# Reordering the hidden-layer matmul accumulation for the first edge group of each later step in the fast path's PE program

A Trainium2 kernel in raw Bass, reviewed for correctness before it was run.

## The reference

~~~python
import numpy as np
import jax
import jax.numpy as jnp
def _softmax(x, axis=-1):
    return jax.nn.softmax(x, axis=axis)
def _gelu(x):
    return jax.nn.gelu(x, approximate=True)
def _silu(x):
    return jax.nn.silu(x)
def _sigmoid(x):
    return jax.nn.sigmoid(x)
def _layernorm(x, axis=-1, eps=1e-05):
    m = jnp.mean(x, axis=axis, keepdims=True)
    v = jnp.var(x, axis=axis, keepdims=True)
    return (x - m) / jnp.sqrt(v + eps)
def _scatter_add(tgt, idx, src, axis=0):
    return tgt.at[idx].add(src)
def _segment_sum(src, seg, n):
    return jax.ops.segment_sum(src, seg, n)
kernel_name = 'mk_gnn_resnorm_d1_gnn_r32_07449a'
def setup_inputs(seed: int=0):
    np.random.seed(seed)
    _w = jnp.asarray
    def _rec_inputs():
        import jax
        import jax.numpy as jnp
        _gk = jax.random.key(seed)
        x = -0.0003713 + 1 * jax.random.normal(jax.random.fold_in(_gk, 1), (3125, 128), jnp.float32)
        src = jax.random.randint(jax.random.fold_in(_gk, 2), (50000,), 0, 3125, jnp.int32)
        dst = jnp.minimum((3125 * jax.random.uniform(jax.random.fold_in(_gk, 3), (50000,)) ** 2.0).astype(jnp.int32), 99999)
        _o = jnp.argsort(dst, stable=True)
        src = src[_o]
        dst = dst[_o]
        edge_attr_4 = 0.000669165 + 0.999965 * jax.random.normal(jax.random.fold_in(_gk, 11), (50000, 4), jnp.float32)
        return (x, src, dst, edge_attr_4)
    x, src, dst, edge_attr_4 = _rec_inputs()
    def _L0_gnn_setup():
        import jax, jax.numpy as jnp
        import numpy as np
        N_NODES = 3125
        N_EDGES = 18750
        D = 128
        H = 256
        RAW = 4
        STEPS = 4
        EPS = 1e-05
        def _swish(v):
            return v * jax.nn.sigmoid(v)
        def _layernorm(v, g, b):
            m = jnp.mean(v, axis=-1, keepdims=True)
            var = jnp.var(v, axis=-1, keepdims=True)
            return (v - m) * jax.lax.rsqrt(var + EPS) * g + b
        key = jax.random.key(seed)
        ks = jax.random.split(key, 16)
        def w(k, shape, fan_in):
            return jax.random.normal(k, shape, dtype=jnp.float32) / np.sqrt(fan_in)
        x = jax.random.normal(ks[0], (N_NODES, D), dtype=jnp.float32)
        edge_index = jax.random.randint(ks[1], (2, N_EDGES), 0, N_NODES, dtype=jnp.int32)
        edge_attr_raw = jax.random.normal(ks[2], (N_EDGES, RAW), dtype=jnp.float32)
        return {'x': x, 'edge_index': edge_index, 'edge_attr_raw': edge_attr_raw, 'enc_W': w(ks[3], (RAW, D), RAW), 'enc_b': jnp.zeros((D,), jnp.float32), 'eW1': w(ks[4], (3 * D, H), 3 * D), 'eb1': jnp.zeros((H,), jnp.float32), 'eW2': w(ks[5], (H, D), H), 'eb2': jnp.zeros((D,), jnp.float32), 'eg': jnp.ones((D,), jnp.float32), 'ebeta': jnp.zeros((D,), jnp.float32), 'nW1': w(ks[6], (2 * D, H), 2 * D), 'nb1': jnp.zeros((H,), jnp.float32), 'nW2': w(ks[7], (H, D), H), 'nb2': jnp.zeros((D,), jnp.float32), 'ng': jnp.ones((D,), jnp.float32), 'nbeta': jnp.zeros((D,), jnp.float32)}
    _L0_gnn_all = _L0_gnn_setup()
    _L0_gnn_in = {k: v for k, v in _L0_gnn_all.items() if k in ('enc_W', 'enc_b', 'eW1', 'eb1', 'eW2', 'eb2', 'eg', 'ebeta', 'nW1', 'nb1', 'nW2', 'nb2', 'ng', 'nbeta')}
    del _L0_gnn_all
    return {'x': x, 'src': src, 'dst': dst, 'edge_attr_4': edge_attr_4, 'L0_gnn_enc_W': _L0_gnn_in['enc_W'], 'L0_gnn_enc_b': _L0_gnn_in['enc_b'], 'L0_gnn_eW1': _L0_gnn_in['eW1'], 'L0_gnn_eb1': _L0_gnn_in['eb1'], 'L0_gnn_eW2': _L0_gnn_in['eW2'], 'L0_gnn_eb2': _L0_gnn_in['eb2'], 'L0_gnn_eg': _L0_gnn_in['eg'], 'L0_gnn_ebeta': _L0_gnn_in['ebeta'], 'L0_gnn_nW1': _L0_gnn_in['nW1'], 'L0_gnn_nb1': _L0_gnn_in['nb1'], 'L0_gnn_nW2': _L0_gnn_in['nW2'], 'L0_gnn_nb2': _L0_gnn_in['nb2'], 'L0_gnn_ng': _L0_gnn_in['ng'], 'L0_gnn_nbeta': _L0_gnn_in['nbeta']}
def reference(x, src, dst, edge_attr_4, L0_gnn_enc_W, L0_gnn_enc_b, L0_gnn_eW1, L0_gnn_eb1, L0_gnn_eW2, L0_gnn_eb2, L0_gnn_eg, L0_gnn_ebeta, L0_gnn_nW1, L0_gnn_nb1, L0_gnn_nW2, L0_gnn_nb2, L0_gnn_ng, L0_gnn_nbeta):
    import jax
    import jax.numpy as jnp
    def _L0_gnn_ref(x, edge_index, edge_attr_raw, enc_W, enc_b, eW1, eb1, eW2, eb2, eg, ebeta, nW1, nb1, nW2, nb2, ng, nbeta):
        import jax, jax.numpy as jnp
        import numpy as np
        N_NODES = 3125
        N_EDGES = 18750
        D = 128
        H = 256
        RAW = 4
        STEPS = 4
        EPS = 1e-05
        def _swish(v):
            return v * jax.nn.sigmoid(v)
        def _layernorm(v, g, b):
            m = jnp.mean(v, axis=-1, keepdims=True)
            var = jnp.var(v, axis=-1, keepdims=True)
            return (v - m) * jax.lax.rsqrt(var + EPS) * g + b
        src = edge_index[0]
        dst = edge_index[1]
        edge_attr = _swish(edge_attr_raw @ enc_W + enc_b)
        for _ in range(STEPS):
            e_in = jnp.concatenate([edge_attr, x[src], x[dst]], axis=-1)
            e_upd = _layernorm(_swish(e_in @ eW1 + eb1) @ eW2 + eb2, eg, ebeta)
            edge_attr = edge_attr + e_upd
            agg = jax.ops.segment_sum(edge_attr, dst, num_segments=N_NODES)
            n_in = jnp.concatenate([x, agg], axis=-1)
            x = x + _layernorm(_swish(n_in @ nW1 + nb1) @ nW2 + nb2, ng, nbeta)
        return x
    edge_index = jnp.stack([src, dst])
    x = _layernorm(x + _L0_gnn_ref(x, edge_index, edge_attr_4, L0_gnn_enc_W, L0_gnn_enc_b, L0_gnn_eW1, L0_gnn_eb1, L0_gnn_eW2, L0_gnn_eb2, L0_gnn_eg, L0_gnn_ebeta, L0_gnn_nW1, L0_gnn_nb1, L0_gnn_nW2, L0_gnn_nb2, L0_gnn_ng, L0_gnn_nbeta), axis=-1)
    return x
_drawn_inputs = setup_inputs
def setup_inputs(seed=0):
    import zlib
    import numpy as np
    out = dict(_drawn_inputs(seed))
    spreads = {'L0_gnn_enc_b': (0.0, 0.1),
     'L0_gnn_eb1': (0.0, 0.1),
     'L0_gnn_eb2': (0.0, 0.1),
     'L0_gnn_eg': (1.0, 0.2),
     'L0_gnn_ebeta': (0.0, 0.1),
     'L0_gnn_nb1': (0.0, 0.738),
     'L0_gnn_nb2': (0.0, 0.487),
     'L0_gnn_ng': (1.0, 0.2),
     'L0_gnn_nbeta': (0.0, 0.1)}
    factors = {}
    for name, (base, spread) in spreads.items():
        noise = np.random.default_rng([zlib.crc32(name.encode()), seed]).standard_normal(out[name].shape)
        drawn = base * np.exp(spread * noise) if base else spread * noise
        out[name] = jnp.asarray(drawn.astype(out[name].dtype))
    for name, factor in factors.items():
        out[name] = (out[name] * factor).astype(out[name].dtype)
    return out
~~~

## The kernel before

This version passed the check below.

Parts that the change does not touch are left out, as marked.

~~~python
from contextlib import ExitStack
import concourse.bass as bass
from concourse import mybir
F32, F16, F8, I32 = mybir.dt.float32, mybir.dt.float16, mybir.dt.float8e4, mybir.dt.int32
ALU = mybir.AluOpType
ACT = mybir.ActivationFunctionType
AX = mybir.AxisListType
ds = bass.ds
P = 128
N, E = 3125, 50000
D, H, RAW, STEPS, EPS = 128, 256, 4, 4, 1e-5
TPG = 4
GE = TPG * P
G1 = -(-E // GE)
NT = -(-N // P)
NPAD = NT * P
G2 = (E + NT * (GE - 1)) // GE
G2 += G2 % 2
LAST = E - (G1 - 1) * GE
CH = 5
NCH = NT // CH
CW = CH * P
EP, EC = 125, 400
R = 4
R8 = 8
RE = 8
HOLD = 2
R12 = 12
LAG = 4
KA = 3 * RAW + 2
AW = RAW * E // EP
EVEN = 16
PARTS = ((0, EP // EVEN * EVEN), (EP // EVEN * EVEN, EP))
WHOLE = (G1 - 1) // EVEN * EVEN
EARLY = 4
SHIFTS = (16, 24, 32, 40, 48)
HALF_N = P // 2
HALF_E = GE // 2
SORT = 15616
SCRATCH = SORT + GE * 12
ARENA = SCRATCH + 6400
RSQRT_SEED = float(0x5F3759DF)
ROOT_C0, ROOT_C1, ROOT_C2 = 1.87661616, -1.25213599, 0.37552002
NEWTON_OPS = 9
def build_program(nc, attr_t, x_in, src_in, dst_in, attr_in, enc_W, enc_b, eW1, eb1, eW2, eb2, eg, ebeta,
                  nW1, nb1, nW2, nb2, ng, nbeta, out):
    ctx = ExitStack()
    with ctx:
        def sb(name, shape, dt):
            return ctx.enter_context(nc.sbuf_tensor(name, shape, dt))
        def sem(name):
            return ctx.enter_context(nc.semaphore(name))
        def dram(name, shape, dt):
            return nc.dram_tensor(name, shape, dt, kind="Internal").ap()
# ... lines 55 to 211 left out
        psum = ctx.enter_context(nc.psum_tensor("psum", [P, 8, 512], F32))
        def ps_h(k):
            return psum[:, 2 * k:2 * k + 2, :]
        def ps_v(k):
# ... lines 216 to 228 left out
        SU = Sems("setup")
        GS = Sems("general")
        Z = Sems("init")
        ES = Sems("edge")
        ND = Sems("node")
# ... lines 234 to 297 left out
        NW = 16 * 20
        NX = 16 * (N // P // 4 + 1)
        def general_sp(sp):
# ... lines 301 to 319 left out
            group_sp(sp)
            sp.wait_ge(SU("cols"), 4)
            sp.wait_ge(SU("x"), NX)
            sp.wait_ge(SU("w"), NW)
# ... lines 324 to 421 left out
        def group_dve(dve):
# ... lines 423 to 452 left out
            dve.wait_ge(SU("groupT"), 1)
            dve.tensor_copy(rel_all[:, :, 0:G2], psum[:, 2, :].rearrange("p (t g) -> p t g", t=TPG)[:, :, 0:G2]).then_inc(SU("cols"), 1)
            dve.wait_ge(SU("groupT"), 2)
            dve.tensor_copy(idx_all[:, :, :].rearrange("p g t -> p t g"),
                            psum[:, 3, :].rearrange("p (t g) -> p t g", t=TPG)[:, :, 0:G2]).then_inc(SU("cols"), 1)
            dve.wait_ge(SU("groupT"), 3)
            dve.tensor_copy(win[0:1, 0:G2], psum[0:1, 0, 128:128 + G2]).then_inc(SU("cols"), 1)
            dve.tensor_scalar(half_win[0:1, :, 0:G2], psum[0:1, 0, 2 * P:4 * P].rearrange("a (h g) -> a h g", h=2)[:, :, 0:G2], 2.0, None, ALU.mult).then_inc(SU("cols"), 1)
        def weight_parts(dve):
            chain = SU("weights")
            n = [0]
            def done(i):
                i.then_inc(chain, 1)
                n[0] += 1
                dve.wait_ge(chain, n[0])
            def centre(w, cols):
                done(dve.tensor_reduce(cols, w, AX.X, ALU.add))
                done(dve.tensor_scalar(cols, cols, -1.0 / D, None, ALU.mult))
# ... lines 471 to 495 left out
        W_OPS = 2 + 6 + 4 + 12
# ... lines 497 to 595 left out
        class Groups:
            U = R
            def __init__(self, S, lo, hi):
                self.S, self.lo, self.hi = S, lo, hi
            def loop(self, eng, body, back, ahead):
                U = self.U
# ... lines 602 to 617 left out
        class Init:
# ... lines 619 to 669 left out
            def pe(self, pe):
# ... lines 671 to 702 left out
                def project(t):
# ... lines 704 to 710 left out
                    pe.matmul(psum[:, 7, 0:H], ones16[:, :], p_bias[:, :], start=False, stop=True,
                              skip_group_check=True).then_inc(S("tab_pq"), 1)
                pe.wait_ge(S("one"), R + 2)
                turn(self.lo)
# ... lines 715 to 776 left out
            def dve(self, dve):
                S, here, count, ring = self.S, self.here, self.count, self.ring
                def matrices_of(g):
# ... lines 780 to 785 left out
                    dve.tensor_tensor(oh0[k].rearrange("p (t n) -> p t n", t=TPG),
                                      node_iota[:, :].unsqueeze(1).to_broadcast([P, TPG, P]),
                                      rel_all[:, :, g:g + 1].to_broadcast([P, TPG, P]), ALU.is_equal, saturate=False).then_inc(S("oh"), 1)
                    dve.wait_ge(S(f"rb{k}"), ring(g))
                    dve.tensor_scalar(oht0[k], rel_b[k], part_cmp[:, :], None, ALU.is_equal, saturate=False).then_inc(S("oht"), 1)
                def add_counts(g):
                    if g not in here:
# ... lines 793 to 819 left out
                for g in range(self.lo, self.hi + 4):
# ... lines 821 to 824 left out
                    add_counts(g - 2)
        I1, I2 = Init(Z, 0, G1, True), Init(Z, G1, G2, False)
        class Edge(Groups):
            U = R8
# ... lines 829 to 831 left out
            def last_step(self, s):
                return isinstance(s, int) and s == STEPS - 1
            def ring(self, s, i, off, r=R):
                return s * len(range(off % r, self.per_step, r)) + i * (self.U // r) + off // r + 1
# ... lines 836 to 842 left out
            def rows_sem(self, off):
                return self.S(f"rows{off % R}" if self.lo == 0 else f"extra_rows{off % R}")
            def newton_base(self, s, i, off):
                return (s * (self.per_step // 2) + i * (self.U // 2) + off // 2) * NEWTON_OPS
            def sp(self, sp, s):
                S = self.S
# ... lines 849 to 888 left out
            def pool(self, pool, s):
                S = self.S
# ... lines 891 to 901 left out
            def pe_parts(self, pe, s):
                S, U = self.S, self.U
                c = lambda i, off: s * self.per_step + U * i + off + 1
                def turn(i, off):
# ... lines 906 to 909 left out
                    if self.has(i, off - 1):
                        pe.wait_ge(S("eT"), c(i, off - 1))
                    for p in range(2):
                        for t in range(TPG):
# ... lines 914 to 916 left out
                def hidden(i, off):
# ... lines 918 to 923 left out
                    fence(pe)
                    for half in range(2):
                        for p in range(2):
                            pe.matmul(ps_h(k2)[:, half, :], q_win[k][:, p * H + half * D:p * H + half * D + D], oht[k],
                                      start=p == 0, stop=False, skip_group_check=True)
                    pe.wait_ge(*self.gathered_dyn(s, i, off))
                    for t in range(TPG):
                        for half in range(2):
                            for p in range(2):
                                x = pe.matmul(ps_h(k2)[:, half, t * P:(t + 1) * P],
                                              rows[k][:, t, p * H + half * D:p * H + half * D + D], ident16[:, :],
                                              start=False, stop=False, skip_group_check=True)
                    x.then_inc(S("src"), 1)
                    pe.wait_ge(S("eT"), c(i, off))
                    for half in range(2):
                        cols = slice(half * D, (half + 1) * D)
                        for w, p in ((w1_hi, 0), (w1_hi, 1), (w1_lo, 0)):
                            x = pe.matmul(ps_h(k2)[:, half, :], w[:, cols], eT[k2][:, p, :],
                                          start=False, stop=w is w1_lo, skip_group_check=True)
                    x.then_inc(S("h"), 1)
                def output(i, off):
# ... lines 945 to 947 left out
                    if self.has(i, off - 2):
                        pe.wait_ge(S("gu"), c(i, off - 2))
                    pe.matmul(ps_v(k2), ones16[:, :], v_bias[:, :], start=True, stop=False, skip_group_check=True)
                    pe.wait_ge(S("hl"), c(i, off))
                    for t in range(TPG):
                        for half in range(2):
                            for h, w in ((hh, w2_hi), (hh, w2_lo), (hl, w2_hi)):
                                x = pe.matmul(ps_v(k2)[:, t * P:(t + 1) * P], h[k2][:, half, t * P:(t + 1) * P], w[:, half, :],
                                              start=False, stop=half == 1 and h is hl, skip_group_check=True)
                    x.then_inc(S("v"), 1)
                def node_sums(i, off):
# ... lines 959 to 966 left out
                    for t in range(TPG):
                        for p in range(2):
                            x = pe.matmul(ps_a[:, 0:P], st_out[k][:, p, t * P:(t + 1) * P], oh[k][:, t * P:(t + 1) * P],
                                          start=t == 0 and p == 0, stop=t == TPG - 1 and p == 1, skip_group_check=True)
                    x.then_inc(S("sum"), 1)
                return turn, hidden, output, node_sums
# ... lines 973 to 984 left out
            def act_parts(self, act, s):
                S, U = self.S, self.U
                c = lambda i, off: s * self.per_step + U * i + off + 1
                def silu(i, off):
# ... lines 989 to 992 left out
                    if self.has(i, off - 2):
                        act.wait_ge(S("v"), c(i, off - 2))
                    act.activation(hh[k2], ps_h(k2), ACT.Silu).then_inc(S("hh"), 1)
                    act.activation(ps_h(k2), ps_h(k2), ACT.Silu).then_inc(S("h32"), 1)
                def squares(i, off):
                    if not self.has(i, off):
# ... lines 999 to 1001 left out
                    if self.has(i, off - 2):
                        act.wait_ge(S("sq"), c(i, off - 2))
                    if off % 2 == 0 and self.has(i, off - 4):
                        act.wait_ge(S("newton"), self.newton_base(s, i, off - 4) + NEWTON_OPS)
                    for t in range(TPG):
# ... lines 1007 to 1010 left out
                def turned(i, off):
# ... lines 1012 to 1015 left out
                    if self.has(i, off - 2):
                        act.wait_ge(S("h"), c(i, off - 2))
                    act.copy(eT[k2], ps_t[:, :].rearrange("c (k e) -> c k e", k=2)).then_inc(S("eT"), 1)
                def high(i, off):
                    if not self.has(i, off):
# ... lines 1021 to 1041 left out
            def dve_slots(self, dve, s):
                S, U = self.S, self.U
                c = lambda i, off: s * self.per_step + U * i + off + 1
                def low(i, off):
# ... lines 1046 to 1050 left out
                    if self.has(i, off - 2):
                        dve.wait_ge(S("v"), c(i, off - 2))
                    dve.scalar_tensor_tensor(hl[k2], ps_h(k2), 1.0, hh[k2], ALU.mult, ALU.subtract).then_inc(S("hl"), 1)
                def gains(i, off):
                    if not self.has(i, off):
# ... lines 1056 to 1109 left out
                def slot(i, j):
                    w = window(i, j - LAG - 3)
                    low(i, j)
                    if j % 2:
# ... lines 1114 to 1124 left out
                        gains(i, j - 1)
                    else:
                        add_window(i, j - LAG - 3, w)
                        low_new(i, j - LAG - 2)
# ... lines 1129 to 1139 left out
        class Fast:
# ... lines 1141 to 1148 left out
            def loaded(self, n):
                return self.S(f"st{n % RE}"), 16 * (self.ring(n, RE) - self.before(n % RE, RE))
            def before(self, k, r):
                return len(range(k, G1, r))
# ... lines 1153 to 1163 left out
            def begin_sp(self, sp):
# ... lines 1165 to 1172 left out
                for k in range(R):
                    sp.wait_ge(Z(f"tab{k}"), 16 * len(range(k, NT, R)))
                sp.wait_ge(SU("cols"), 4)
            def encoded(self, n):
                return ps_v(n % 2) if n >= 2 else psum[:, 7, :]
            def encodes(self, pe):
                def encode(n):
# ... lines 1180 to 1188 left out
                    pe.matmul(self.encoded(n), enc14[:, :], at14[n % R][0:KA, :],
                              start=True, stop=True, skip_group_check=True).then_inc(Z("encm"), 1)
                return encode
            def begin_pe(self, pe):
# ... lines 1193 to 1201 left out
                def project(t):
# ... lines 1203 to 1205 left out
                    pe.matmul(psum[:, t % R, :], xT_all[:, t * P:(t + 1) * P], w_pq[:, :, :].rearrange("p k h -> p (k h)"),
                              start=True, stop=False, skip_group_check=True)
                    pe.matmul(psum[:, t % R, 0:H], ones16[:, :], p_bias[:, :], start=False, stop=True,
                              skip_group_check=True).then_inc(Z("tab_pq"), 1)
                encode = self.encodes(pe)
                pe.wait_ge(SU("xcopy"), 1)
# ... lines 1212 to 1214 left out
                pe.wait_ge(SU("p_bias"), 1)
                pe.wait_ge(SU("cols"), 4)
                for t in range(NT):
                    project(t)
# ... lines 1219 to 1222 left out
            def encode_acts(self, act):
# ... lines 1224 to 1230 left out
                def high(n):
                    if n >= G1:
                        return
                    act.wait_ge(Z("enc"), n + 1)
                    if n >= RE:
                        act.wait_ge(self.S("turned"), n - RE + 1)
                    act.copy(turned_in[n % RE][:, 0, :], e0f[n % 2]).then_inc(Z("hi"), 1)
                return silu, high
            def begin_act(self, act):
# ... lines 1240 to 1261 left out
            def first_matrices(self, dve):
                def matrices_of(n):
# ... lines 1264 to 1269 left out
                    dve.wait_ge(Z(f"rb{k}"), 16 * self.ring(n))
                    dve.tensor_scalar(oht[n % R12], rel_w[k], part_cmp[:, :], None, ALU.is_equal, saturate=False).then_inc(Z("oht"), 1)
                    dve.tensor_tensor(oh[n % R12].rearrange("p (t n) -> p t n", t=TPG),
                                      node_iota[:, :].unsqueeze(1).to_broadcast([P, TPG, P]),
                                      rel_all[:, :, n:n + 1].to_broadcast([P, TPG, P]), ALU.is_equal, saturate=False).then_inc(Z("oh"), 1)
                def low(n):
                    if n >= G1:
                        return
                    dve.wait_ge(Z("hi"), n + 1)
                    dve.scalar_tensor_tensor(turned_in[n % RE][:, 1, :], e0f[n % 2], 1.0, turned_in[n % RE][:, 0, :],
                                             ALU.mult, ALU.subtract).then_inc(Z("lo"), 1)
                return matrices_of, low
# ... lines 1282 to 1302 left out
            def sp(self, sp, s, node):
                S = self.S
# ... lines 1305 to 1308 left out
                def load_state(n):
                    sp.wait_ge(S("turned") if n - RE < G1 else S("new"), n - RE + 1)
                    sp.wait_ge(S(f"out{(n - G1) % R}"), 16 * self.ring(n - G1))
                    sp.dma_start(st_in[n % RE].rearrange("p k e -> p (k e)"), state[n % G1, :, :]).then_inc(S(f"st{n % RE}"), 16)
                def load_matrices(n):
                    sp.wait_ge(S("h"), n - R + 1)
                    sp.wait_ge(S("sum"), n - R12 + 1)
                    sp.dma_start(both[n % R12], matrices[n % G1, :, :]).then_inc(S(f"oh{n % R}"), 16)
                def load_rows(n):
                    k = n % R
                    if s == 0 and n >= R:
                        sp.wait_ge(S("h"), n - R + 1)
                    for h in range(2):
# ... lines 1322 to 1328 left out
                for n in range(first, first + G1 + LAG + 6):
                    if first + 3 <= n < first + G1:
                        if s:
                            load_state(n)
                            load_matrices(n)
                        elif n + 1 < G1:
                            load_inputs(n + 1)
                    if s == 0 and 3 <= n < G1 + 3:
                        store_matrices(n - 3)
                    if first <= n - LAG - 6 < first + G1 and s < STEPS - 1:
                        store(n - LAG - 6)
                    if n < first + G1:
                        load_rows(n)
                if s == 0:
                    for k in range(R):
                        sp.wait_ge(S(f"oh{k}"), 16 * self.before(k, R))
                if s < STEPS - 1:
                    for n in range(first + G1, first + G1 + 3):
                        load_state(n)
                        load_matrices(n)
                node(sp, s)
            def pool(self, pool, s):
                S = self.S
                if s:
                    for t in range(CH):
                        pool.wait_ge(ND(f"tab{t}"), 16 * NCH * s)
                else:
                    pool.wait_ge(SU("cols"), 4)
                    for k in range(R):
                        pool.wait_ge(Z(f"tab{k}"), 16 * len(range(k, NT, R)))
                for n in range(s * G1, (s + 1) * G1):
                    if n >= R:
                        pool.wait_ge(S("src"), n - R + 1)
                    for t in range(TPG):
                        if t == HOLD and n > R:
                            pool.wait_ge(S("v"), n - R)
                        pool.indirect_dma_start(
                            out=rows[n % R][:, t, :], out_offset=None, in_=p_table,
                            in_offset=bass.IndirectOffsetOnAxis(ap=idx_all[:, n % G1, t:t + 1], axis=0),
                        ).then_inc(S(f"rows{n % R}"), 16)
            def pe(self, pe, s, node):
                S = self.S
                first, last = s * G1, (s + 1) * G1 - 1
                def hidden(n):
                    k, k2 = n % R, n % 2
                    both_hot = oht[n % R12]
                    if s:
                        pe.wait_ge(S(f"oh{k}"), 16 * self.ring(n))
                    else:
                        pe.wait_ge(Z("oht"), n + 1)
                    pe.wait_ge(S(f"q{k}"), 32 * self.ring(n))
                    fence(pe)
                    for half in range(2):
                        for h in range(2):
                            pe.matmul(ps_h(k2)[:, half, h * HALF_E:(h + 1) * HALF_E],
                                      q_win[k][:, h * H + half * D:h * H + half * D + D],
                                      both_hot[:, h * HALF_E:(h + 1) * HALF_E],
                                      start=h == 0, stop=False, skip_group_check=True)
                    pe.wait_ge(*self.gathered(n))
                    for t in range(TPG):
                        for half in range(2):
                            for p in range(2):
                                x = pe.matmul(ps_h(k2)[:, half, t * P:(t + 1) * P],
                                              rows[k][:, t, p * H + half * D:p * H + half * D + D], ident16[:, :],
                                              start=False, stop=False, skip_group_check=True)
                    x.then_inc(S("src"), 1)
                    if s:
                        pe.wait_ge(S("eT"), n - G1 + 1)
                    else:
                        pe.wait_ge(Z("lo"), n + 1)
                    old = eT[k2] if s else turned_in[n % RE]
                    for half in range(2):
                        cols = slice(half * D, (half + 1) * D)
                        for w, p in ((w1_hi, 0), (w1_hi, 1), (w1_lo, 0)):
                            x = pe.matmul(ps_h(k2)[:, half, :], w[:, cols], old[:, p, :],
                                          start=False, stop=w is w1_lo, skip_group_check=True)
                    x.then_inc(S("h"), 1)
                def turn(n):
                    if not first <= n <= last or s == 0:
                        return
                    pe.wait_ge(*self.loaded(n))
                    for p in range(2):
                        for t in range(TPG):
                            m = p * TPG + t
                            x = pe.transpose(ps_t[:, m * P:(m + 1) * P], st_in[n % RE][:, p, t * P:(t + 1) * P], ident16[:, :])
                    x.then_inc(S("transposed"), 1)
                def output(n):
                    k2 = n % 2
                    if s == 0:
                        pe.wait_ge(Z("enc"), min(n + 3, G1))
                    if n >= 2:
                        pe.wait_ge(S("gu"), n - 1)
                    pe.matmul(ps_v(k2), ones16[:, :], v_bias[:, :], start=True, stop=False, skip_group_check=True)
                    pe.wait_ge(S("hl"), n + 1)
                    for t in range(TPG):
                        for half in range(2):
                            for h, w in ((hh, w2_hi), (hh, w2_lo), (hl, w2_hi)):
                                x = pe.matmul(ps_v(k2)[:, t * P:(t + 1) * P], h[k2][:, half, t * P:(t + 1) * P], w[:, half, :],
                                              start=False, stop=half == 1 and h is hl, skip_group_check=True)
                    x.then_inc(S("v"), 1)
                def turn_back(n):
                    if n < first or s:
                        return
                    if n:
                        pe.wait_ge(S("new"), n)
                    for t in range(TPG):
                        for p in range(2):
                            x = pe.matmul(ps_e[:, t * P:(t + 1) * P], turned_in[n % RE][:, p, t * P:(t + 1) * P], ident16[:, :],
                                          start=t == 0 and p == 0, stop=p == 1, skip_group_check=True)
                    x.then_inc(S("turned"), 1)
                def node_sums(n):
                    if n < first:
                        return
                    pe.wait_ge(S("el"), n + 1)
                    if n:
                        pe.wait_ge(S("added"), n)
                    if s == 0:
                        pe.wait_ge(Z("oh"), n + 1)
                    fence(pe)
                    for t in range(TPG if s == 0 else 0):
                        pe.matmul(ps_a[:, P:2 * P], ones16[:, :], oh[n % R12][:, t * P:(t + 1) * P],
                                  start=t == 0, stop=t == TPG - 1, skip_group_check=True)
                    for t in range(TPG):
                        for p in range(2):
                            x = pe.matmul(ps_a[:, 0:P], st_out[n % R][:, p, t * P:(t + 1) * P], oh[n % R12][:, t * P:(t + 1) * P],
                                          start=t == 0 and p == 0, stop=t == TPG - 1 and p == 1, skip_group_check=True)
                    x.then_inc(S("sum"), 1)
                chunk_hidden, node_output, node_tables_of = node.pe_parts(pe, s)
                def node_hidden(c):
                    if s == 0:
                        pe.wait_ge(SU("seeded"), c + 1)
                    chunk_hidden(c)
                encode = self.encodes(pe) if s == 0 else nothing
                if s:
                    pe.wait_ge(ND("plo"), NT * s)
                else:
                    pe.wait_ge(Z("tab_lo"), NT)
                    pe.wait_ge(SU("weights"), W_OPS)
# ... lines 1467 to 1504 left out
            def act(self, act, s, node):
                S = self.S
                first, last = s * G1, (s + 1) * G1 - 1
                def silu(n):
                    k2 = n % 2
                    act.wait_ge(S("h"), n + 1)
                    if n >= 2:
                        act.wait_ge(S("v"), n - 1)
                    act.activation(hh[k2], ps_h(k2), ACT.Silu).then_inc(S("hh"), 1)
                    act.activation(ps_h(k2), ps_h(k2), ACT.Silu).then_inc(S("h32"), 1)
                def squares(n):
                    k2, pair = n % 2, n // 2 % 2
                    act.wait_ge(S("v"), n + 1)
                    if n >= 2:
                        act.wait_ge(S("sq"), n - 1)
                    if n % 2 == 0 and n >= 4:
                        act.wait_ge(S("newton"), self.newton_base(n - 4) + NEWTON_OPS)
                    for t in range(TPG):
# ... lines 1523 to 1537 left out
                def turned(n):
# ... lines 1539 to 1541 left out
                    if n - 2 >= G1:
                        act.wait_ge(S("h"), n - 1)
                    act.copy(eT[n % 2], ps_t[:, :].rearrange("c (k e) -> c k e", k=2)).then_inc(S("eT"), 1)
                encode_silu, encode_high = self.encode_acts(act) if s == 0 else (nothing, nothing)
                turned(first)
                for n in range(first, last + 1):
# ... lines 1548 to 1578 left out
            def dve(self, dve, s, node):
                S = self.S
# ... lines 1581 to 1583 left out
                def low(n):
# ... lines 1585 to 1589 left out
                    if n >= 2:
                        dve.wait_ge(S("v"), n - 1)
                    dve.scalar_tensor_tensor(hl[k2], ps_h(k2), 1.0, hh[k2], ALU.mult, ALU.subtract).then_inc(S("hl"), 1)
                def gains(n):
                    if not here(n):
# ... lines 1595 to 1611 left out
                def scale(n, t):
# ... lines 1613 to 1615 left out
                    if t == 0:
                        dve.wait_ge(S("newton"), self.newton_base(n) + NEWTON_OPS)
                        dve.wait_ge(S("gu"), n + 1)
                        if s:
                            dve.wait_ge(*self.loaded(n))
                        else:
                            dve.wait_ge(S("turned"), n + 1)
                        if n >= R:
                            dve.wait_ge(S("el"), n - R + 1)
                    cols = slice(t * P, (t + 1) * P)
                    old = st_in[n % RE][:, 1, cols] if s else ps_e[:, cols]
                    x = dve.scalar_tensor_tensor(e_new[k][:, cols], gu[k][:, cols], rs[pair][:, m:m + 1], old, ALU.mult, ALU.add)
                    if t == TPG - 1 and s:
                        x.then_inc(S("scaled"), 1)
                    elif t == TPG - 1:
                        x.then_inc(S("new"), 1)
                def add_old(n):
                    if not here(n) or s == 0:
                        return
                    dve.wait_ge(S("scaled"), n - G1 + 1)
                    dve.scalar_tensor_tensor(e_new[n % R], e_new[n % R], 1.0, st_in[n % RE][:, 0, :],
                                             ALU.mult, ALU.add).then_inc(S("new"), 1)
                def low_new(n):
# ... lines 1639 to 1647 left out
                def add_window(n, w):
# ... lines 1649 to 1653 left out
                    if s == 0:
                        dve.tensor_tensor(agg_deg[:, :, ds(w, P)], agg_deg[:, :, ds(w, P)],
                                          ps_a[:, 0:2 * P].rearrange("p (k f) -> p k f", k=2), ALU.add).then_inc(S("added"), 1)
                    else:
                        dve.tensor_tensor(agg[:, ds(w, P)], agg[:, ds(w, P)], ps_a[:, 0:P], ALU.add).then_inc(S("added"), 1)
                def seed_chunk(c):
                    if s:
                        return
                    dve.wait_ge(S("added"), last + 1 if c == NCH - 1 else last - LAG - 3)
                    cols = slice(c * CW, (c + 1) * CW)
                    dve.scalar_tensor_tensor(agg[:, cols], degree[:, cols], beta_sum[:, :], agg[:, cols],
                                             ALU.mult, ALU.add).then_inc(SU("seeded"), 1)
                matrices_of, first_low = self.first_matrices(dve) if s == 0 else (nothing, nothing)
                def slot(n):
                    w = window(n - LAG - 3)
# ... lines 1669 to 1672 left out
                    if n % 2:
# ... lines 1674 to 1681 left out
                        if s:
                            add_old(n - LAG)
                        else:
                            low_new(n - LAG - 2)
                        root(n - 3, 8, 9)
                        gains(n - 1)
                    else:
                        low_new(n - LAG - 2)
                        for t in range(TPG):
# ... lines 1691 to 1694 left out
                for g in range(G1 + 4):
# ... lines 1696 to 1698 left out
                    if g in SHIFTS:
                        if s:
                            dve.wait_ge(node.S("xTp"), 2 * node.counts(s - 1, SHIFTS.index(g))[1] + 2)
                        shift(SHIFTS.index(g))
                    if g - 4 in SHIFTS and node.final:
                        add_root(SHIFTS.index(g - 4))
                update(0, nothing)
# ... lines 1706 to 1732 left out
        HALF = CW // 2
        QUARTERS = [(half, m) for half in range(2) for m in range(2)]
# ... lines 1735 to 1740 left out
        class Node:
# ... lines 1742 to 1745 left out
            def schedule(self, hidden, output, tables):
                hidden(0)
                for c in range(NCH):
                    if c + 1 < NCH:
                        hidden(c + 1)
                    output(c, lambda: tables(c - 1) if c else None)
                tables(NCH - 1)
            def pe(self, pe, s):
# ... lines 1754 to 1757 left out
            def sp(self, sp, s):
                S = self.S
# ... lines 1760 to 1781 left out
            def pe_parts(self, pe, s):
                S = self.S
                def hidden(c):
                    if not self.update:
                        return
                    a, _ = self.counts(s, c)
                    for j, (half, m) in enumerate(QUARTERS):
                        if 4 * c + j >= 2:
                            pe.wait_ge(S("act1"), 4 * a + j - 1)
                        cols = slice(c * CW + half * HALF, c * CW + (half + 1) * HALF)
                        for k, rhs in enumerate((xT_all, agg)):
                            x = pe.matmul(ps_n(c, j), nw1[:, k, m * P:(m + 1) * P], rhs[:, cols], start=k == 0, stop=k == 1)
                        x.then_inc(S("hid"), 1)
                def output(c, after):
# ... lines 1796 to 1800 left out
                    for t in range(CH):
                        pe.wait_ge(S("act1"), 4 * a + (2 if t < 2 else 4))
                        pe.matmul(ps_u(t), ones16[:, :], u_bias[:, :], start=True, stop=False, skip_group_check=True)
                        for k in range(2):
                            x = pe.matmul(ps_u(t), hN[c % 2][:, k, t * P:(t + 1) * P], nw2[:, k, :], start=False, stop=k == 1,
                                          skip_group_check=True)
                        x.then_inc(S("u"), 1)
                    after()
                def tables(c):
# ... lines 1810 to 1814 left out
                    for t in range(CH):
                        if t == CH - 1:
                            pe.wait_ge(S("xT"), 2 * b + 1)
                        elif t == 0 and c:
                            pe.wait_ge(S("xT"), 2 * b)
                        x = pe.transpose(psum[:, 3, (t % 4) * P:(t % 4 + 1) * P], x_all[:, c * CH + t, :], ident32[:, :])
                        if t >= CH - 2:
                            x.then_inc(S("xTp"), 1)
                    for t in range(CH):
                        pe.wait_ge(S("xT"), 2 * b + 1 + (t == CH - 1))
                        if t >= 3:
                            pe.wait_ge(S("plo"), CH * b + t - 2)
                        elif t < 2 and c:
                            pe.wait_ge(S("plo"), CH * b + t - 1)
                        cols = slice(c * CW + t * P, c * CW + (t + 1) * P)
                        pe.matmul(ps_p(t), xT_all[:, cols], w_pq[:, :, :].rearrange("p k h -> p (k h)"),
                                  start=True, stop=False, skip_group_check=True)
                        pe.matmul(ps_p(t)[:, 0:H], ones16[:, :], p_bias[:, :], start=False, stop=True,
                                  skip_group_check=True).then_inc(S("pq"), 1)
                return hidden, output, tables
            def act_parts(self, act, s):
                S = self.S
                def hidden(c):
# ... lines 1838 to 1840 left out
                    if c >= 2:
                        act.wait_ge(S("u"), CH * (a - 1))
                    for j, (half, m) in enumerate(QUARTERS):
                        act.wait_ge(S("hid"), 4 * a + j + 1)
                        act.activation(hN[c % 2][:, m, half * HALF:(half + 1) * HALF], ps_n(c, j), ACT.Silu,
                                       bias=nb1_col[:, m:m + 1]).then_inc(S("act1"), 1)
                def output(c, after):
# ... lines 1848 to 1883 left out
            def dve_parts(self, dve, s):
                S = self.S
# ... lines 1886 to 1941 left out
            def dve(self, dve, s):
# ... lines 1943 to 1950 left out
                for t in range(CH):
                    low(NCH - 1, t)
        node_mid = Node(ND, True, True, False)
        node_end = Node(ND, True, False, True)
        def general_or_not(eng, then, otherwise):
            eng.wait_ge(SU("flag"), 1)
# ... lines 1957 to 1975 left out
        def general_steps(eng, presort, first_init, init_extra, begin, edges, edges_extra, node, last_node, end_phase, looped):
# ... lines 1977 to 1997 left out
            if looped:
                with eng.Fori(0, STEPS - 1) as s:
                    step(s, node)
            else:
                for s in range(STEPS - 1):
                    step(s, node)
            step(STEPS - 1, last_node)
        def node_of(s):
            return node_end if s == STEPS - 1 else node_mid
        @block.sync
        def _(sp):
            def end_phase():
                sp.sem_inc(phase, 1)
            def fast():
                group_sp(sp)
# ... lines 2013 to 2051 left out
_INS = ['x', 'src', 'dst', 'edge_attr_4', 'L0_gnn_enc_W', 'L0_gnn_enc_b', 'L0_gnn_eW1', 'L0_gnn_eb1',
        'L0_gnn_eW2', 'L0_gnn_eb2', 'L0_gnn_eg', 'L0_gnn_ebeta', 'L0_gnn_nW1', 'L0_gnn_nb1', 'L0_gnn_nW2',
        'L0_gnn_nb2', 'L0_gnn_ng', 'L0_gnn_nbeta']
def kernel(**inputs):
# ... lines 2056 to 2061 left out
    for name in _INS:
        a = _np.ascontiguousarray(inputs[name])
        arrays[f"in_{name}"] = a
        args.append(nc.dram_tensor(f"in_{name}", a.shape, _mybir.dt.from_np(a.dtype), kind="ExternalInput").ap())
    args.append(nc.dram_tensor("out_0", (N, D), _mybir.dt.float32, kind="ExternalOutput").ap())
    attr_t = _np.ascontiguousarray(_np.asarray(inputs["edge_attr_4"]).T)
    arrays["in_edge_attr_t"] = attr_t
    args.insert(0, nc.dram_tensor("in_edge_attr_t", attr_t.shape, _mybir.dt.from_np(attr_t.dtype), kind="ExternalInput").ap())
# ... lines 2070 to 2073 left out
~~~

## The change

In steps after the first, the PE waits at the start of the step for window tables and gathered rows before it can begin the first group's hidden layer. The change moves that group's old-state product (`w1_hi`/`w1_lo` against `eT`) to the front of the accumulation, so that it runs while the loads and gathers are still in flight. The start flag moves to the first old-state matmul and the stop flag to the last gathered-row matmul. `S("src")` stays on the final matmul of the group, and `S("h")` is raised after it.

~~~diff
--- before.py
+++ after.py
@@ -1371,8 +1371,24 @@
                 first, last = s * G1, (s + 1) * G1 - 1
                 def hidden(n):
                     k, k2 = n % R, n % 2
                     both_hot = oht[n % R12]
+                    early = s > 0 and n == first
+                    def old_state():
+                        if s:
+                            pe.wait_ge(S("eT"), n - G1 + 1)
+                        else:
+                            pe.wait_ge(Z("lo"), n + 1)
+                        old = eT[k2] if s else turned_in[n % RE]
+                        for half in range(2):
+                            cols = slice(half * D, (half + 1) * D)
+                            for w, p in ((w1_hi, 0), (w1_hi, 1), (w1_lo, 0)):
+                                x = pe.matmul(ps_h(k2)[:, half, :], w[:, cols], old[:, p, :],
+                                              start=early and w is w1_hi and p == 0, stop=not early and w is w1_lo,
+                                              skip_group_check=True)
+                        return x
+                    if early:
+                        old_state()
                     if s:
                         pe.wait_ge(S(f"oh{k}"), 16 * self.ring(n))
                     else:
                         pe.wait_ge(Z("oht"), n + 1)
@@ -1382,28 +1398,21 @@
                         for h in range(2):
                             pe.matmul(ps_h(k2)[:, half, h * HALF_E:(h + 1) * HALF_E],
                                       q_win[k][:, h * H + half * D:h * H + half * D + D],
                                       both_hot[:, h * HALF_E:(h + 1) * HALF_E],
-                                      start=h == 0, stop=False, skip_group_check=True)
+                                      start=h == 0 and not early, stop=False, skip_group_check=True)
                     pe.wait_ge(*self.gathered(n))
                     for t in range(TPG):
                         for half in range(2):
                             for p in range(2):
                                 x = pe.matmul(ps_h(k2)[:, half, t * P:(t + 1) * P],
                                               rows[k][:, t, p * H + half * D:p * H + half * D + D], ident16[:, :],
-                                              start=False, stop=False, skip_group_check=True)
+                                              start=False, stop=early and t == TPG - 1 and p == 1, skip_group_check=True)
                     x.then_inc(S("src"), 1)
-                    if s:
-                        pe.wait_ge(S("eT"), n - G1 + 1)
+                    if early:
+                        pe.sem_inc(S("h"), 1)
                     else:
-                        pe.wait_ge(Z("lo"), n + 1)
-                    old = eT[k2] if s else turned_in[n % RE]
-                    for half in range(2):
-                        cols = slice(half * D, (half + 1) * D)
-                        for w, p in ((w1_hi, 0), (w1_hi, 1), (w1_lo, 0)):
-                            x = pe.matmul(ps_h(k2)[:, half, :], w[:, cols], old[:, p, :],
-                                          start=False, stop=w is w1_lo, skip_group_check=True)
-                    x.then_inc(S("h"), 1)
+                        old_state().then_inc(S("h"), 1)
                 def turn(n):
                     if not first <= n <= last or s == 0:
                         return
                     pe.wait_ge(*self.loaded(n))
~~~

## The check

The check is the build for the chip, then a run in the instruction-level simulator with its race detector on. The run must end, and the outputs must be finite and agree with the reference within bounds. The ways it can end:

A. it passes
B. a data race: two accesses to the same memory (SBUF, PSUM or DRAM) that nothing orders, a PSUM bank conflict among them
C. a semaphore race: a wait that different increments can meet, or an increment or clear that is not ordered with a wait and can change what the wait sees
D. deadlock or hang: instructions wait on each other for ever, whether the build finds the cycle, the simulator stops, or the run times out
E. NaN or inf turns up in an output or on the way
F. wrong values: finite, but they differ from the reference by more than the check allows
G. a read of memory that was never written or still holds another tile's data, or an access out of bounds
H. the build refuses the kernel: no space, an operand or instruction that the hardware rules do not allow, or a check of the builder such as low-precision accumulation
I. the chip stops the program with an error

## The review, before the run

`early = s > 0 and n == first` holds for n = 98, 196 and 294 (G1 = 98). All are even, so `k2` = 0 and `ps_h(0)` is PSUM banks 0 and 1. All other groups keep the old order and still attach `S("h")` to the last w1 matmul.

**Accumulation flags: safe.** For each half, the first matmul is `w1_hi`, p = 0, with start set. It writes all 512 columns of its bank, so it clears and then sets every written bit. The other old-state, window and row matmuls use start=False and add. The stop flag lands only on columns 384 to 511. The passing code already stops only part of a bank (`psum[:, t % R, 0:H]` after a whole-bank start), and `skip_group_check=True` is kept.

**Bank reuse: safe.** The early product no longer sits behind the window-load wait. `pe.wait_ge(ND("plo"), NT * s)` still stands ahead of the step's `hidden` calls. The table code itself treats `plo` as the release of `ps_p`. The previous edge step's readers of `ps_h` are covered by `pe.wait_ge(S("hl"), n + 1)` in `output`.

**eT wait: safe.** The target n - G1 + 1 is unchanged. `turn(first)` must already precede `hidden(first)`, because the old `hidden` also waited for eT. `turned(first)` on ACT needs nothing that this group's gathers produce. No new cycle appears.

**Counts: safe.** `S("src")` and `S("h")` still rise once per group. Earlier `S("h")` increments are known to have landed through the h, hh, hl chain, so the total is not ambiguous.

**Numerics: safe.** Only the fp32 addition order changes.

**Least trusted place: `pe.sem_inc(S("h"), 1)`.** Before the change, `S("h")` was raised by the completion of the last matmul into `ps_h`. In the early case that matmul carries only `S("src")`, and `S("h")` comes from a separate semaphore instruction behind it. The Trainium skill's PSUM page says that semaphore operations run on the sequencer. The sequencer waits only for earlier engine work to be dispatched, not finished. Program order on PE therefore does not make this increment a completion signal.

At n = 98 there are 6 old-state, 4 window and 16 row matmuls. Once `gathered(n)` is met, the 16 row matmuls can all be queued, since TensorE's queue is 64 deep. The sequencer can then raise `S("h")` to 99 while they are still writing banks 0 and 1.

ACT's `silu(98)` waits only on `act.wait_ge(S("h"), n + 1)`, and on `S("v")` for an older group. It then runs `act.activation(hh[k2], ps_h(k2), ACT.Silu)`, followed by a second activation that writes `ps_h(k2)` in place. Neither waits on `S("src")`; the visible `S("src")` wait is in the Pool program. Nothing orders PE's row writes with ACT's read and write of the same banks and partitions. That is a PSUM race and also a bank collision. On values, `hh` would miss part of the gathered term, or late products would be added to already activated data.

The same weak signal frees other buffers. `load_matrices` uses `sp.wait_ge(S("h"), n - R + 1)`, but its `S("sum")` wait and the distance to reuse make that less pressing. The ACT access is immediate.

`fence(pe)` does not help, because it stands before the window matmuls. No drain or wait on `S("src")` separates the last row matmul from the increment. A sound form would have a matmul's completion raise `S("h")`, have PE wait for `S("src")` first, or put the increment on a drain.

The remaining doubt is whether the simulator treats a PE semaphore instruction as ordered behind earlier matmuls. If it does, the version passes.

Chances: A 0.17, B 0.68, C 0.06, D 0.02, E 0.01, F 0.04, G 0.01, H 0.01, I 0.00.

Forecast: B

## The result

The version failed with a data race.

~~~text
PsumBankConflict: PSUM bank conflict (core 0): Activation READ(psum) and the earlier PE WRITE(psum) both use PSUM bank 0, partitions 0-31, and nothing orders them: the earlier instruction is PE instruction #7366 and engine Activation is only synchronized with PE instructions through #7342. Two engines may not access one 2048-byte PSUM bank within the same 32-partition quadrant at the same time, reads included and whether or not their bytes overlap (here partitions 0-127 on PE and 0-127 on Activation): the bank is one single-ported RAM per partition and the hardware does not arbitrate. On trn2 the NEFF runs to completion and NRT reports TRAINIUM_NC_ERROR_TYPE_PSUM_COLLISION (NRT_EXEC_COMPLETED_WITH_ERR, code 1004), a colliding read can return corrupted data and a colliding Activation or DVE write is mostly dropped; measured for every pairing of a PE write, an Activation read or write and a DVE read or write in one block, clean across quadrants and across banks. Order the two with a semaphore wait, or put them on different banks. (neuron-cc's scheduler fences such pairs, in a pass concourse does not run; Tile serializes the accesses to each PSUM bank.)
Prior Instruction I-92602 :  PE Matmult out=[dt.float32@psum_set+384:[[4096, 128], [1, 128]]] in=[dt.float16@ident16_set:[[128, 128], [1, 128]], dt.float16@arena_set+32512:[[56320, 128], [1, 128]]] start_tensor_calc=False stop_tensor_calc=True tile_size=(128, 128) tile_position=(0, 0) 
Current Instruction I-74589 : ACT Activation wait:S[edge_v]>=97 out=[dt.float16@arena_set:[[56320, 128], [1, 1024]]] in=[dt.float32@psum_set:[[4096, 128], [1, 1024]], 0, 1, 0] func=ActivationFunctionType.Silu  update:S[edge_hh]++1
~~~

## The repair

A later version passed the same check. Against the failing version:

~~~diff
--- before.py
+++ after.py
@@ -1388,34 +1388,37 @@
                         return x
                     if early:
                         old_state()
                     if s:
                         pe.wait_ge(S(f"oh{k}"), 16 * self.ring(n))
                     else:
                         pe.wait_ge(Z("oht"), n + 1)
                     pe.wait_ge(S(f"q{k}"), 32 * self.ring(n))
                     fence(pe)
+                    def old_nodes(half, h):
+                        return pe.matmul(ps_h(k2)[:, half, h * HALF_E:(h + 1) * HALF_E],
+                                         q_win[k][:, h * H + half * D:h * H + half * D + D],
+                                         both_hot[:, h * HALF_E:(h + 1) * HALF_E],
+                                         start=h == 0 and not early, stop=early and half + h == 2, skip_group_check=True)
                     for half in range(2):
                         for h in range(2):
-                            pe.matmul(ps_h(k2)[:, half, h * HALF_E:(h + 1) * HALF_E],
-                                      q_win[k][:, h * H + half * D:h * H + half * D + D],
-                                      both_hot[:, h * HALF_E:(h + 1) * HALF_E],
-                                      start=h == 0 and not early, stop=False, skip_group_check=True)
+                            if not early or half + h < 2:
+                                old_nodes(half, h)
                     pe.wait_ge(*self.gathered(n))
                     for t in range(TPG):
                         for half in range(2):
                             for p in range(2):
                                 x = pe.matmul(ps_h(k2)[:, half, t * P:(t + 1) * P],
                                               rows[k][:, t, p * H + half * D:p * H + half * D + D], ident16[:, :],
-                                              start=False, stop=early and t == TPG - 1 and p == 1, skip_group_check=True)
+                                              start=False, stop=False, skip_group_check=True)
                     x.then_inc(S("src"), 1)
                     if early:
-                        pe.sem_inc(S("h"), 1)
+                        old_nodes(1, 1).then_inc(S("h"), 1)
                     else:
                         old_state().then_inc(S("h"), 1)
                 def turn(n):
                     if not first <= n <= last or s == 0:
                         return
                     pe.wait_ge(*self.loaded(n))
                     for p in range(2):
                         for t in range(TPG):
                             m = p * TPG + t
~~~

## Which parts matter

Each of these was run through the same check:

- only the part of the repair at lines 1397 to 1402 (from `for half in range(2):`) of the failing version: failed with a data race, as before

## Why

**Cause.** The change splits two events that used to share one instruction. Before, the last matmul into `ps_h(k2)` was a `w1_lo` product, and its `then_inc(S("h"), 1)` fired when that matmul completed. For an early group the last matmul is now a gathered-row product. It carries `x.then_inc(S("src"), 1)`, and `S("h")` is raised by the separate line `pe.sem_inc(S("h"), 1)`.

That line is a semaphore instruction. It is not tied to the completion of any matmul. The Trainium skill's PSUM page says the sequencer executes such instructions once earlier work is dispatched, so they are no completion signal.

**The message.** `S("h")` rises once per group, so groups 0 to 97 bring it to 98. The `sem_inc` of group 98, the first early group, brings it to 99. On ACT, `silu(98)` waits for `S("h")` at 99 and `S("v")` at n - 1 = 97.

The tool's current instruction carries `wait:S[edge_v]>=97` and `update:S[edge_hh]++1`. It is therefore the first activation of `silu(98)`, `act.activation(hh[k2], ps_h(k2), ACT.Silu)`. It reads 1024 columns from column 0, which is banks 0 and 1.

The prior instruction is a matmul with `ident16` as an operand, output at `psum_set+384`, 128 columns wide, with the stop flag set. In `hidden(98)` that is t = 3, half = 0, p = 1. It is the 14th of the 16 row matmuls and the last one that writes bank 0. The wait on `S("h")` was met, yet nothing ordered that write before the read.

The numbers #7342 and #7366 differ by 24. If only matmuls are numbered, 6 old-state, 4 window and 14 row matmuls make exactly 24. ACT would then be ordered with nothing in this accumulation. How the tool numbers instructions is not shown, so this is only a reading.

**The repair.** The line that removes the fault is `old_nodes(1, 1).then_inc(S("h"), 1)`, which replaces `pe.sem_inc(S("h"), 1)`. One window product, half 1 and h = 1, is held back and issued after the row matmuls. `S("src")` stays on the last row matmul, and a later matmul exists to carry `S("h")`. Matmuls complete in program order, so its completion also covers every row matmul in both banks. This is a cure: the signal again follows the last write to both banks.

The part at lines 1397 to 1402 makes this possible. It defines `old_nodes` and skips the (1, 1) product in the loop. Run alone, it failed with a data race, as before; the `sem_inc` was still there. Alone it would also drop that product from the sum for an early group, but the run ended on the race first.

The stop flag moves from the row matmuls to `old_nodes(1, 1)`. The PSUM page says `last_mm` has no observable effect on trn2, so, taking the stop flag as that bit, this should be bookkeeping that orders nothing between engines.

**Not settled.** The last-line replacement cannot stand alone, since it calls `old_nodes`; no run separates it from the stop-flag edit. Making PE wait for `S("src")` at n + 1 before the `sem_inc` might also have served; not run. The message printed names one conflict, so the second activation's in-place write of `ps_h(k2)` and the accesses to bank 1 were not reported separately.

## On a chip

Yes, it could do harm. The PSUM page says a sequencer increment can fire while matmuls are still in flight, and that a TensorE write meeting a ScalarE read in the same bank and quadrant raises `PSUM_COLLISION` (status 1004), with the read mostly returning wrong data. How often the two would overlap in this kernel is not run.

## The review in hindsight

The review was right, on the step "Program order on PE therefore does not make this increment a completion signal." It set `pe.sem_inc(S("h"), 1)` beside the old `x.then_inc(S("h"), 1)`. It then asked which instruction's completion each one reports, and followed `S("h")` to its reader, `silu(98)`.

The tool named the same group, through the wait on 97, and the same first activation. It also named a row matmul as the unordered write. The review put `old_state`, flags, bank reuse and counts aside as safe, and the repaired version kept the early product and passed.

It proposed "have a matmul's completion raise `S("h")`", which is what the repair does. Its other two forms, a wait on `S("src")` and a drain, are not run. No real flaw shows in the review.

## What to carry to other kernels

When an accumulation is reordered, find the matmul that is now last and check that each "result ready" semaphore is raised by the completion of that matmul or a later one. A standalone increment behind the matmul in the same program, with no drain and no wait on the matmul's completion between them, is not equivalent, because the sequencer may run it once the matmul is only dispatched. If the last matmul already carries another semaphore, one way out is to hold back one term of the sum and let it carry the second signal, as the passing version does. A semaphore count that adds up says nothing about what its increment proves.
